# A change to a kernel

A Trainium2 kernel in raw Bass. Each change is traced through the code before it is run; then its result is given, and at the end why.

## The inputs

The reference program's inputs, by name, type and shape:

~~~text
L0_attn_x: float32 [16, 256, 128]
L0_attn_Wq: float32 [128, 128]
L0_attn_bq: float32 [128]
L0_attn_Wk: float32 [128, 128]
L0_attn_bk: float32 [128]
L0_attn_Wv: float32 [128, 128]
L0_attn_bv: float32 [128]
L0_ffn_wqkv: float32 [2, 128, 1536]
L0_ffn_q_scale: float32 [2, 64]
L0_ffn_k_scale: float32 [2, 64]
L0_ffn_wo: float32 [2, 512, 128]
L0_ffn_ln_g: float32 [2, 128]
L0_ffn_ln_b: float32 [2, 128]
L0_ffn_w1: float32 [2, 128, 682]
L0_ffn_b1: float32 [2, 682]
L0_ffn_w2: float32 [2, 341, 128]
L0_ffn_b2: float32 [2, 128]
L1_attn_W_kqv: float32 [128, 384]
L1_attn_m: float32 [16, 1, 1]
L1_ffn_Wg: float32 [8, 128]
L1_ffn_bg: float32 [8]
L1_ffn_W1: float32 [8, 64, 128]
L1_ffn_W2: float32 [8, 128, 64]
~~~

## The kernel

This version passes the check below. Parts that the changes do not touch are left out, as marked.

~~~python
import math
from contextlib import ExitStack
import numpy as np
import concourse.bass as bass
from concourse import mybir
F32 = mybir.dt.float32
ALU = mybir.AluOpType
ACT = mybir.ActivationFunctionType
AX = mybir.AxisListType
P = 128
SEQ = 256
TPS = SEQ // P
LANES = 4
BANK = 512
LN_EPS = 1e-5
LOWEST = -3.0e38
MASKED = -1.0e30
HEADS_A, HD_A = 16, 8
QUADS = HEADS_A // 4
ITERS = 6
HEADS_B, HD_B, WIN = 8, 64, 64
INNER = HEADS_B * HD_B
HID = 341
EXPERTS, RANK = 8, 64
# ... lines 25 to 30 stand in the diff
        for lane in range(LANES):
            for engine in ("pe", "act", "dve", "pool"):
                self.sems[lane, engine] = ctx.enter_context(nc.semaphore(f"{phase}_{engine}_lane{lane}"))
                self.count[lane, engine] = 0
    def of(self, lane):
        def did(name):
            engine = name.split(".")[0]
            self.count[lane, engine] += 1
            self.step[lane, name] = (self.sems[lane, engine], self.count[lane, engine])
            return self.sems[lane, engine], 1
        def at(name):
            return self.step[lane, name]
        return did, at
# ... lines 44 to 62 left out
def bc(ap, width):
    return ap.unsqueeze(len(ap.shape)).broadcast_to([*ap.shape, width])
def bass_four_blocks(nc, io):
# ... lines 66 to 68 left out
    top = ExitStack()
    with top:
        def sb(ctx, name, shape, dt=F32):
            return ctx.enter_context(nc.sbuf_tensor(name, shape, dt))
        psum = top.enter_context(nc.psum_tensor("psum", [P, 2 * LANES, BANK], F32))
        stream = sb(top, "stream", [P, n_tiles, P])
# ... lines 75 to 96 stand in the diff
            inv_c, scaled_inv_c = sb(a, "inv_c", [P, 1]), sb(a, "scaled_inv_c", [P, 1])
            peak_one = sb(a, "peak_one", [1, 1])
# ... lines 99 to 102 left out
            q_t = [sb(a, f"a_q{n}", [P, SEQ]) for n in range(LANES)]
# ... lines 104 to 106 left out
            small = [sb(a, f"a_small{n}", [P, 64]) for n in range(LANES)]
# ... lines 108 to 114 left out
            sp.dma_start(ident[:, :], io["ident"]).then_inc(*ident_load.one())
            x_load = []
            for g in range(0, n_tiles, TG):
# ... lines 118 to 124 stand in the diff
            n_norm = [0]
            def norm_step():
# ... lines 127 to 161 left out
            def pe_kern2(lane):
                did, at = one.of(lane)
                b0 = psum[:, 2 * lane, :]
                apart = state[lane][:, :, 0:P]
                exps = (turn[lane][:, 0:4 * P].rearrange("p (j m) -> p j m", j=4), raw[lane][:, 4:8, :])
                for b in range(lane, n_seq, LANES):
# ... lines 168 to 178 left out
                    for g in range(0, QUADS, 2):
# ... lines 180 to 182 left out
                        for h in range(2):
                            if g:
                                pe.wait_ge(*at(f"dve.colmax{h}"))
                            rows = slice(32 * (g + h), 32 * (g + h) + 32)
# ... lines 187 to 465 left out
            def dve_nystrom(lane):
# ... lines 467 to 471 left out
                for b in range(lane, n_seq, LANES):
# ... lines 473 to 484 left out
                    for g in range(QUADS):
# ... lines 486 to 540 left out
                        for i in range(TPS):
                            tokens = stream[:, TPS * b + i, :].rearrange("p (a c) -> p a c", c=32)
# ... lines 543 to 549 left out
            def pool_nystrom(lane):
                did, at = two_.of(lane)
                st, part, lin, diff, sep, turned, rows = views(lane)
# ... lines 553 to 583 left out
        wo = [sb(top, f"b_wo{n}", [P, INNER // P, P]) for n in range(2)]
        rope = [sb(top, f"b_rope{n}", [P, 4, TPS, HD_B]) for n in range(2)]
        band = sb(top, "b_band", [P, KEYS])
        minus_half = sb(top, "minus_half", [P, 2 * HEADS_B])
# ... lines 588 to 593 left out
        c_wq, c_wk = sb(top, "c_wq", [P, P]), sb(top, "c_wk", [P, P])
        c_wv = sb(top, "c_wv", [P, P])
        c_bias = sb(top, "c_bias", [P, HEADS_A, KEYS])
        d_wg, d_bg, d_order = (sb(top, f"d_{n}", [P, EXPERTS]) for n in ("wg", "bg", "order"))
        d_w1 = sb(top, "d_w1", [P, EXPERTS * RANK])
        d_w2 = sb(top, "d_w2", [P, EXPERTS * RANK // P, P])
# ... lines 600 to 610 stand in the diff
        x_out = [Loads(nc, top, f"store_lane{n}") for n in range(LANES)]
# ... lines 612 to 616 left out
        for n in range(2):
            sp.dma_start(rope[n][:, :, :, :], io["b_rope"]).then_inc(*b_load[n].one())
            for dst, src in ((wqkv[n][:, :], "b_wqkv"), (gain[n][:, :, :], "b_gain"), (wo[n][:, :, :], "b_wo"),
                             (f_w1[n][:, :], "f_w1"), (f_w2[n][:, :, :], "f_w2"), (f_b1[n][:, :, :], "f_b1"),
                             (f_b2[n][:, :], "f_b2"), (f_g[n][:, :], "f_g"), (f_b[n][:, :], "f_b")):
                sp.dma_start(dst, io[src][n]).then_inc(*b_load[n].one())
        for dst, src in ((slope[:, :], "c_slope"), (rel[:, :], "c_rel"), (causal[:, :], "c_causal"), (c_wq[:, :], "c_wq"),
                         (c_wk[:, :], "c_wk"), (c_wv[:, :], "c_wv"), (d_wg[:, :], "d_wg"), (d_bg[:, :], "d_bg"),
                         (d_order[:, :], "d_order"), (d_w1[:, :], "d_w1"), (d_w2[:, :, :], "d_w2")):
            sp.dma_start(dst, io[src]).then_inc(*cd_load.one())
        zeroed = top.enter_context(nc.semaphore("zeroed"))
        tables = top.enter_context(nc.semaphore("tables"))
# ... lines 629 to 641 stand in the diff
        SPANS_B, SPANS_C = [(0, P), (P + P - WIN, KEYS)], [(0, P), (P, KEYS)]
        def dve_stats(lane, src):
            did, at = seq.of(lane)
            stats_, mv, var, rs = norm_of(small[lane])
# ... lines 646 to 689 left out
        def pe_turn(lane, here):
# ... lines 691 to 693 left out
            mm.then_inc(*did("pe.turned"))
        def act_turn(lane, shift):
            did, at = seq.of(lane)
            dst, bank = feats[lane], psum[:, 2 * lane, :]
            act.wait_ge(*at("pe.turned"))
            if shift:
                act.activation(dst[0:64, :], bank[0:64, 0:SEQ], ACT.Copy)
                act.activation(dst[64:P, 1:SEQ], bank[64:P, 0:SEQ - 1], ACT.Copy).then_inc(*did("act.feat"))
            else:
                act.activation(dst[:, :], bank[:, 0:SEQ], ACT.Copy).then_inc(*did("act.feat"))
        def dve_peaks(lane, h, spans, bias, ex, sm):
# ... lines 705 to 719 stand in the diff
            pe.wait_ge(*at("act.feat"))
# ... lines 721 to 726 stand in the diff
                yield
# ... lines 728 to 898 stand in the diff
            yield
            pool.wait_ge(tables, layer + 1)
            for kind in range(2):
                for i in range(TPS):
                    sin = rope[layer][:, 2 * kind + 1, i, :].unsqueeze(1).broadcast_to([P, HEADS_B, HD_B])
                    pool.wait_ge(*at(f"act.copied{i}"))
                    pool.tensor_tensor(by_head(t2, i)[:, :, 0:hh], by_head(x_, i)[:, :, hh:], sin[:, :, 0:hh], ALU.mult)
                    pool.tensor_tensor(by_head(t2, i)[:, :, hh:], by_head(x_, i)[:, :, 0:hh], sin[:, :, hh:],
# ... lines 907 to 933 stand in the diff
            h_tok = work[lane][:, 0, 0:SEQ].rearrange("p (i d) -> p i d", i=TPS)
            gate = work[lane][:, 1, 0:3 * SEQ].rearrange("p (c t) -> p c t", c=3)
            normed_t = work[lane][:, 2, 0:SEQ]
# ... lines 937 to 965 left out
        def act_forward(lane, layer):
# ... lines 967 to 973 left out
            act.activation(h_tok, psum[:, 2 * lane + 1, 0:SEQ].rearrange("p (i d) -> p i d", i=TPS), ACT.Copy).then_inc(*did("act.h_tok"))
# ... lines 975 to 979 left out
            for c, (lo, n) in enumerate(CHUNKS):
# ... lines 981 to 986 stand in the diff
        def dve_forward(lane, layer, here):
            did, at = seq.of(lane)
            two = both(lane)
            gate = work[lane][:, 1, 0:3 * SEQ].rearrange("p (c t) -> p c t", c=3)
# ... lines 991 to 1011 left out
            dve.tensor_tensor(here, here, psum[:, 2 * lane + 1, 0:SEQ].rearrange("p (i d) -> p i d", i=TPS), ALU.add).then_inc(*did("dve.here"))
            yield
        def pool_forward(lane, layer, here):
# ... lines 1015 to 1017 left out
            pool.tensor_tensor(here, here, f_b2[layer][:, :].unsqueeze(1).broadcast_to([P, TPS, P]), ALU.add).then_inc(*did("pool.biased"))
            yield
            pool_rstd(lane)
            yield
# ... lines 1022 to 1028 stand in the diff
        def pe_causal(lane, here):
            did, at = seq.of(lane)
            b0, b1, hT = psum[:, 2 * lane, :], psum[:, 2 * lane + 1, :], feats[lane]
            q_t, k_t, rows, ex, exp_t = c_views(lane)
            pe.wait_ge(*at("dve.scaled"))
            pe_turn(lane, here)
# ... lines 1035 to 1060 stand in the diff
                        for n in range(3):
                            mm = pe.transpose(psum[:, 2 * lane + h, n * P:(n + 1) * P], ex[:, h, n * P:(n + 1) * P], ident[:, :])
                        mm.then_inc(*did(f"pe.turned{h}"))
# ... lines 1064 to 1159 stand in the diff
            by_tile = [work[lane][:, 2, 16 * n:16 * n + 16].rearrange("p (i e) -> p i e", i=TPS) for n in range(5)]
            by_row = [work[lane][:, 2, 128 + TPS * n:128 + TPS * (n + 1)] for n in range(5)]
            return hid, hid_t, by_tile, by_row
        def pe_experts(lane, here):
            did, at = seq.of(lane)
            b0, two, hT = psum[:, 2 * lane, :], both(lane), feats[lane]
# ... lines 1166 to 1194 left out
        def act_experts(lane):
# ... lines 1196 to 1199 left out
            yield
            act.wait_ge(*at("dve.gap"))
# ... lines 1202 to 1207 stand in the diff
            act.activation(hid_t[:, 0, :], psum[:, 2 * lane, :], ACT.Copy).then_inc(*did("act.half"))
            yield
            yield
        def dve_experts(lane, here):
# ... lines 1212 to 1215 left out
            def one_hot(dst, values, v):
                dve.tensor_tensor(dst, values, bc(v, EXPERTS), ALU.is_equal).then_inc(*did("dve.equal"))
# ... lines 1218 to 1339 left out
def layouts(inputs):
    a = {k: np.asarray(v) for k, v in inputs.items()}
    f = np.float32
    def rows(v):
        return np.ascontiguousarray(np.broadcast_to(v, (P, *v.shape)))
    t = {"x": a["L0_attn_x"], "ident": np.eye(P, dtype=f)}
# ... lines 1346 to 1352 stand in the diff
    t["b_wo"] = a["L0_ffn_wo"].reshape(2, INNER // P, P, P).transpose(0, 2, 1, 3)
    half = np.arange(0, HD_B, 2, dtype=f)
    inv_freq = (1.0 / f(10000.0) ** (half / f(HD_B))).astype(f)
# ... lines 1356 to 1360 left out
    scale = base[None, :] ** power[:, None]
    scale = np.concatenate([scale, scale], -1).astype(f)
    sign = np.concatenate([-np.ones(HD_B // 2), np.ones(HD_B // 2)]).astype(f)
    cos, sin = np.cos(freqs), np.sin(freqs) * sign
    rope = np.stack([cos * scale, sin * scale, cos / scale, sin / scale])
# ... lines 1366 to 1378 left out
    b1 = np.zeros((2, 2, 3 * P), f)
# ... lines 1380 to 1403 left out
~~~

## The check

Each version is built for the chip and then run in the instruction-level simulator with its race detector on. The run must end, and the outputs must be finite and agree with the reference within bounds. A version can fail by a data race, a semaphore race, a deadlock, NaN or inf, wrong values, a read of memory that it has not written, or a refusal by the build. The simulator fills memory that was never written with NaN and refuses most reads of bytes that still belong to an earlier tile.

## Change 1, to the kernel above

~~~diff
--- before.py
+++ after.py
@@ -25,6 +25,7 @@
 KEYS = 3 * P
 MW = P + HD_A
 SIGMA = 2.75 / 4.0
+LOG_AND_EXP = "natural_log_exp_and_others"
 class Signals:
     def __init__(self, nc, ctx, phase):
         self.sems, self.count, self.step = {}, {}, {}
@@ -75,22 +76,15 @@
         ident = sb(top, "ident", [P, P])
         ones = sb(top, "ones", [P, P])
         eps = sb(top, "eps", [P, 1])
-        head_mask = sb(top, "head_mask", [P, HEADS_A])
+        pick = sb(top, "pick", [P, 8])
         x_dram = io["x"].rearrange("b (i p) d -> p (b i) d", p=P)
         out_dram = io["out"].rearrange("b (i p) d -> p (b i) d", p=P)
         TG = min(8, n_tiles)
         def both(lane):
             return psum[:, 2 * lane:2 * lane + 2, :]
-        def diagonal(t):
-            flat = t.rearrange("p j c -> p (j c)")
-            return bass.AP(flat.tensor, flat.offset, [flat.ap[0], [32 + HD_A, 4], [1, HD_A]])
-        def separated(g, dst, src):
-            n = src.shape[1]
-            return dst, src.unsqueeze(1).broadcast_to([P, 4, n]), bc(head_mask[:, 4 * g:4 * g + 4], n)
         with ExitStack() as a:
             wq, wk, wv = sb(a, "a_wq", [P, P]), sb(a, "a_wk", [P, P]), sb(a, "a_wv", [P, P])
             bq, bk, bv = sb(a, "a_bq", [P, 1]), sb(a, "a_bk", [P, 1]), sb(a, "a_bv", [P, P])
-            pick = sb(a, "a_pick", [P, 8])
             kern2 = sb(a, "kern2", [P, n_seq * HEADS_A, P])
             colmax = sb(a, "colmax", [P, n_seq * QUADS])
             peak_row = sb(a, "peak_row", [1, P])
@@ -118,7 +112,7 @@
                 x_load.append(Loads(nc, top, f"load_x{g}"))
                 sp.dma_start(stream[:, g:g + TG, :], x_dram[:, g:g + TG, :]).then_inc(*x_load[-1].one())
             for dst, src in ((wq[:, :], "a_wq"), (wk[:, :], "a_wk"), (wv[:, :], "a_wv"), (bq[:, :], "a_bq"),
-                             (bk[:, :], "a_bk"), (bv[:, :], "a_bv"), (pick[:, :], "pick"), (head_mask[:, :], "head_mask")):
+                             (bk[:, :], "a_bk"), (bv[:, :], "a_bv"), (pick[:, :], "pick")):
                 sp.dma_start(dst, io[src]).then_inc(*a_load.one())
             norm_dve = top.enter_context(nc.semaphore("norm_dve"))
             norm_act = top.enter_context(nc.semaphore("norm_act"))
@@ -600,11 +594,11 @@
         x_buf = [sb(top, f"x{n}", [P, TPS, P]) for n in range(LANES)]
         feats = [sb(top, f"feat{n}", [P, SEQ]) for n in range(LANES)]
         work = [sb(top, f"work{n}", [P, 3, TPS * INNER]) for n in range(LANES)]
-        four = [sb(top, f"four{n}", [P, HEADS_B // 2, SEQ]) for n in range(LANES)]
-        eight = [sb(top, f"eight{n}", [P, 2, HEADS_B // 2, SEQ]) for n in range(LANES)]
-        o_more = [sb(top, f"o_more{n}", [P, 2, SEQ]) for n in range(LANES)]
-        small = [sb(top, f"small{n}", [P, 128]) for n in range(LANES)]
-        apart = [sb(top, f"apart{n}", [P, TPS, 4, 32]) for n in range(LANES)]
+        q_turn = [sb(top, f"q_turn{n}", [P, HEADS_B // 2, SEQ]) for n in range(LANES)]
+        k_turn = [sb(top, f"k_turn{n}", [P, HEADS_B // 2, SEQ]) for n in range(LANES)]
+        values = [sb(top, f"values{n}", [P, TPS, HEADS_B, HD_B + 1]) for n in range(LANES)]
+        c_values = [sb(top, f"c_values{n}", [P, TPS, HEADS_A, HD_A + 1]) for n in range(LANES)]
+        small = [sb(top, f"small{n}", [P, 160]) for n in range(LANES)]
         gain = [sb(top, f"b_gain{n}", [P, 4, HD_B]) for n in range(2)]
         slope, rel, causal = sb(top, "c_slope", [P, HEADS_A]), sb(top, "c_rel", [P, KEYS]), sb(top, "c_causal", [P, KEYS])
         x_in = [Loads(nc, top, f"load_x_lane{n}") for n in range(LANES)]
@@ -629,13 +623,15 @@
         dve.memset(minus_half[:, :], -0.5)
         for n in range(LANES):
             dve.memset(feats[n][64:P, 0:1], 0.0)
-            dve.memset(apart[n][:, :, :, :], 0.0)
-            mark = pool.memset(eight[n][:, :, :, :], 0.0)
+            dve.memset(values[n][:, :, :, HD_B:HD_B + 1], 1.0)
+            mark = pool.memset(c_values[n][:, :, :, HD_A:HD_A + 1], 1.0)
         mark.then_inc(zeroed, 1)
         dve.memset(small[0][:, 64:65], 0.0).then_inc(zeroed, 1)
         for engine in (pe, act, dve, pool):
             engine.wait_ge(zeroed, 2)
+        act.preload_act_table_set(LOG_AND_EXP)
         seq = Signals(nc, top, "seq")
+        head_of = lambda g, j: 8 * (g % 2) + 4 * (j // 2) + 2 * (g // 2) + j % 2
         norm_of = lambda sm: (sm[:, 64:76].rearrange("p (i s) -> p i s", i=TPS), sm[:, 76:80].rearrange("p (i s) -> p i s", i=TPS),
                               sm[:, 80:82], sm[:, 82:84])
         CHUNKS = [(0, P), (P, P), (2 * P, HID - 2 * P)]
@@ -705,15 +701,19 @@
             did, at = seq.of(lane)
             for i, (lo, hi) in enumerate(spans):
                 mark = dve.tensor_tensor_reduce(out=ex[:, lo:hi], in0=psum[:, 2 * lane + h, lo:hi], in1=bias[:, lo:hi], scale=1.0,
-                                                scalar=LOWEST, op0=ALU.add, op1=ALU.max, accum_out=sm[:, 8 * h + i:8 * h + i + 1])
+                                                scalar=LOWEST, op0=ALU.add, op1=ALU.max, accum_out=sm[:, 2 * h + i:2 * h + i + 1])
             mark.then_inc(*did(f"dve.peak{h}"))
+        def b_views(lane):
+            x_, t1, t2 = (work[lane][:, n, :].rearrange("p (i c) -> p i c", i=TPS) for n in range(3))
+            ex, et = (work[lane][:, n, 0:2 * KEYS].rearrange("p (h k) -> p h k", h=2) for n in range(2))
+            o_rows = work[lane][:, 2, :].rearrange("p (i c) -> p i c", i=TPS)
+            o_turn = work[lane][:, 0, :].rearrange("p (c t) -> p c t", c=4)
+            return x_, t1, t2, ex, et, o_rows, o_turn
         def pe_local(lane, layer, here):
             did, at = seq.of(lane)
-            hT, x_ = feats[lane], work[lane][:, 0, :].rearrange("p (i c) -> p i c", i=TPS)
-            v_sb = work[lane][:, 2, :].rearrange("p (i c) -> p i c", i=TPS)
-            et = work[lane][:, 1, 0:2 * KEYS].rearrange("p (h k) -> p h k", h=2)
-            ex = work[lane][:, 0, 0:2 * KEYS].rearrange("p (h k) -> p h k", h=2)
-            o_t = [work[lane][:, c, 2 * KEYS:2 * KEYS + SEQ] if c < 2 else o_more[lane][:, c - 2, :] for c in range(4)]
+            hT = feats[lane]
+            x_, t1, t2, ex, et, o_rows, o_turn = b_views(lane)
+            b0 = psum[:, 2 * lane, :]
             pe_turn(lane, here)
             yield
             pe.wait_ge(*b_load[layer].all())
@@ -721,6 +721,7 @@
             for kind in range(2):
                 if kind:
                     pe.wait_ge(*at("act.turned"))
+                    pe.wait_ge(*at("dve.turned"))
                 for i in range(TPS):
                     pe.matmul(psum[:, 2 * lane + i, :], hT[:, i * P:(i + 1) * P], wqkv[layer][:, kind * INNER:(kind + 1) * INNER],
                               start=True, stop=True).then_inc(*did(f"pe.projected{i}"))
@@ -728,171 +729,161 @@
                 yield
                 yield
                 for i in range(TPS):
-                    pe.wait_ge(*at(f"dve.roped{i}"))
+                    pe.wait_ge(*at(f"pool.roped{i}"))
                     for c in range(4):
                         mm = pe.transpose(psum[:, 2 * lane + i, c * P:(c + 1) * P], x_[:, i, c * P:(c + 1) * P], ident[:, :])
                     mm.then_inc(*did(f"pe.turned{i}"))
                 yield
             pe.wait_ge(*at("act.turned"))
+            pe.wait_ge(*at("dve.turned"))
             for i in range(TPS):
                 pe.matmul(psum[:, 2 * lane + i, :], hT[:, i * P:(i + 1) * P], wqkv[layer][:, 2 * INNER:3 * INNER],
                           start=True, stop=True).then_inc(*did(f"pe.projected{i}"))
             yield
             pe.wait_ge(*at("act.v"))
+            pe.wait_ge(*at("dve.v"))
             pe.wait_ge(*at("pool.gap"))
             for c in range(HEADS_B // 2):
+                if c:
+                    pe.wait_ge(*at("dve.o"))
+                for i, (lo, hi) in enumerate(SPANS_B):
+                    for h in range(2):
+                        rows = slice(64 * h, 64 * h + 64)
+                        mm = pe.matmul(psum[:, 2 * lane + h, lo:hi], q_turn[lane][rows, c, i * P:(i + 1) * P],
+                                       k_turn[lane][rows, c, i * (P - WIN):i * (P - WIN) + hi - lo], start=True, stop=True)
+                        if i:
+                            mm.then_inc(*did(f"pe.scored{h}"))
+                yield
                 for h in range(2):
-                    bank = psum[:, 2 * lane + h, :]
-                    if c:
-                        pe.wait_ge(*at(("act.o0", "dve.o1")[h]))
-                    pe.matmul(bank[:, 0:P], four[lane][:, c, 0:P], eight[lane][:, h, c, 0:P], start=True, stop=True)
-                    pe.matmul(bank[:, P + P - WIN:KEYS], four[lane][:, c, P:SEQ],
-                              eight[lane][:, h, c, P - WIN:SEQ], start=True, stop=True).then_inc(*did(f"pe.scored{h}"))
-                yield
-                yield
-                for h in range(2):
-                    pe.wait_ge(*at(("pool.weighed0", "dve.weighed1")[h]))
+                    pe.wait_ge(*at(f"act.exped{h}"))
                     for n in range(3):
                         mm = pe.transpose(psum[:, 2 * lane + h, n * P:(n + 1) * P], ex[:, h, n * P:(n + 1) * P], ident[:, :])
                     mm.then_inc(*did(f"pe.turned{h}"))
                 yield
+                pe.wait_ge(*at("act.et0"))
+                pe.wait_ge(*at("dve.et1"))
                 for h in range(2):
-                    bank, v_of = psum[:, 2 * lane + h, :], c * P + 64 * h
-                    pe.wait_ge(*at(("act.et0", "dve.et1")[h]))
-                    pe.matmul(bank[0:64, 0:SEQ], v_sb[:, 0, v_of:v_of + 64], et[:, h, 0:SEQ], start=True, stop=False)
-                    pe.matmul(bank[0:64, P:SEQ], v_sb[:, 1, v_of:v_of + 64], et[:, h, SEQ:KEYS], start=False,
-                              stop=True).then_inc(*did(f"pe.o{h}"))
-                yield
-            pe.wait_ge(*at("act.o0"))
-            pe.wait_ge(*at("dve.o1"))
+                    for i in range(TPS):
+                        out = b0[:, 65 * (2 * h + i):65 * (2 * h + i) + 65]
+                        mm = pe.matmul(out, et[:, h, i * P:(i + 1) * P], values[lane][:, 0, 2 * c + h, :], start=True, stop=(i == 0))
+                        if i:
+                            mm = pe.matmul(out, et[:, h, 2 * P:KEYS], values[lane][:, 1, 2 * c + h, :], start=False, stop=True)
+                mm.then_inc(*did("pe.o"))
+                yield
+            pe.wait_ge(*at("dve.o"))
             for i in range(TPS):
                 for c in range(4):
-                    mm = pe.matmul(psum[:, 2 * lane, i * P:(i + 1) * P], o_t[c][:, i * P:(i + 1) * P], wo[layer][:, c, :],
+                    mm = pe.transpose(psum[:, 2 * lane + i, c * P:(c + 1) * P], o_rows[:, i, c * P:(c + 1) * P], ident[:, :])
+                mm.then_inc(*did(f"pe.turned{i}"))
+            yield
+            pe.wait_ge(*at("act.o_turn"))
+            pe.wait_ge(*at("dve.o_turn"))
+            for i in range(TPS):
+                for c in range(4):
+                    mm = pe.matmul(b0[:, i * P:(i + 1) * P], o_turn[:, c, i * P:(i + 1) * P], wo[layer][:, c, :],
                                    start=(c == 0), stop=(c == 3))
             mm.then_inc(*did("pe.wo"))
             yield
         def act_local(lane, layer):
             did, at = seq.of(lane)
-            x_, t1, v_sb = (work[lane][:, n, :].rearrange("p (i c) -> p i c", i=TPS) for n in range(3))
-            et = work[lane][:, 1, 0:2 * KEYS].rearrange("p (h k) -> p h k", h=2)
-            ex = work[lane][:, 0, 0:2 * KEYS].rearrange("p (h k) -> p h k", h=2)
-            o_t = [work[lane][:, c, 2 * KEYS:2 * KEYS + SEQ] if c < 2 else o_more[lane][:, c - 2, :] for c in range(4)]
+            x_, t1, t2, ex, et, o_rows, o_turn = b_views(lane)
             sm = small[lane]
+            quarters = lambda bank: bank.rearrange("p (c t) -> p c t", c=4)
             act_turn(lane, True)
             yield
             for kind in range(2):
                 for i in range(TPS):
                     act.wait_ge(*at(f"pe.projected{i}"))
                     act.activation(x_[:, i, :], psum[:, 2 * lane + i, :], ACT.Copy).then_inc(*did(f"act.copied{i}"))
-                    act.wait_ge(*at(f"act.copied{i}"))
-                    act.activation(t1[:, i, :], x_[:, i, :], ACT.Square).then_inc(*did(f"act.squared{i}"))
-                yield
-                yield
-                yield
-                for i in range(TPS):
-                    act.wait_ge(*at(f"pe.turned{i}"))
-                    source = psum[:, 2 * lane + i, :].rearrange("p (c t) -> p c t", c=4)
-                    if kind == 0:
-                        mark = act.activation(four[lane][:, :, i * P:(i + 1) * P], source, ACT.Copy)
-                    else:
-                        for h in range(2):
-                            half = slice(64 * h, 64 * h + 64)
-                            mark = act.activation(eight[lane][half, h, :, i * P:(i + 1) * P], source[half], ACT.Copy)
-                mark.then_inc(*did("act.turned"))
-                yield
-            for i in range(TPS):
-                act.wait_ge(*at(f"pe.projected{i}"))
-                mark = act.activation(v_sb[:, i, :], psum[:, 2 * lane + i, :], ACT.Copy)
-            mark.then_inc(*did("act.v"))
+                    act.activation(t1[:, i, :], psum[:, 2 * lane + i, :], ACT.Square).then_inc(*did(f"act.squared{i}"))
+                yield
+                act.wait_ge(*at("dve.clipped"))
+                act.activation(sm[:, 128:144], sm[:, 16:32], ACT.Ln).then_inc(*did("act.log"))
+                act.wait_ge(*at("act.log"))
+                norms = (sm[:, 96:112], sm[:, 32:48])[kind]
+                act.activation(norms, sm[:, 128:144], ACT.Exp, scale=-0.5).then_inc(*did("act.norm"))
+                yield
+                yield
+                act.wait_ge(*at("pe.turned0"))
+                act.activation((q_turn, k_turn)[kind][lane][:, :, 0:P], quarters(psum[:, 2 * lane, :]), ACT.Copy).then_inc(*did("act.turned"))
+                yield
+            act.wait_ge(*at("pe.projected0"))
+            act.activation(values[lane][:, 0, :, 0:HD_B], psum[:, 2 * lane, :].rearrange("p (h d) -> p h d", d=HD_B),
+                           ACT.Copy).then_inc(*did("act.v"))
             yield
             for c in range(HEADS_B // 2):
                 for h in range(2):
                     eights = sm[:, 48:64].rearrange("p (i h) -> p h i", i=TPS)[:, 2 * c + h, :]
-                    act.wait_ge(*at(f"dve.negated{h}"))
+                    act.wait_ge(*at("dve.negated"))
                     for i, (lo, hi) in enumerate(SPANS_B):
-                        mark = act.activation(ex[:, h, lo:hi], ex[:, h, lo:hi], ACT.Exp, bias=sm[:, 8 * h + 2 + i:8 * h + 3 + i],
-                                              scale=eights[:, i:i + 1], accum_out=sm[:, 8 * h + 6 + i:8 * h + 7 + i])
+                        mark = act.activation(ex[:, h, lo:hi], ex[:, h, lo:hi], ACT.Exp, bias=sm[:, 4 + 2 * h + i:5 + 2 * h + i],
+                                              scale=eights[:, i:i + 1])
                     mark.then_inc(*did(f"act.exped{h}"))
-                yield
                 yield
                 act.wait_ge(*at("pe.turned0"))
                 act.activation(et[:, 0, :], psum[:, 2 * lane, 0:KEYS], ACT.Copy).then_inc(*did("act.et0"))
                 yield
-                act.wait_ge(*at("pe.o0"))
-                act.activation(o_t[c][0:64, :], psum[0:64, 2 * lane, 0:SEQ], ACT.Copy).then_inc(*did("act.o0"))
-                yield
+                yield
+            act.wait_ge(*at("pe.turned0"))
+            act.activation(o_turn[:, :, 0:P], quarters(psum[:, 2 * lane, :]), ACT.Copy).then_inc(*did("act.o_turn"))
+            yield
             yield
         def dve_local(lane, layer, here):
             did, at = seq.of(lane)
-            x_, t1, t2 = (work[lane][:, n, :].rearrange("p (i c) -> p i c", i=TPS) for n in range(3))
-            et = work[lane][:, 1, 0:2 * KEYS].rearrange("p (h k) -> p h k", h=2)
-            ex = work[lane][:, 0, 0:2 * KEYS].rearrange("p (h k) -> p h k", h=2)
-            o_t = [work[lane][:, c, 2 * KEYS:2 * KEYS + SEQ] if c < 2 else o_more[lane][:, c - 2, :] for c in range(4)]
-            sm = small[lane]
-            by_head = lambda t, i: t[:, i, :].rearrange("p (h d) -> p h d", d=HD_B)
-            yield
-            dve.wait_ge(tables, layer + 1)
+            x_, t1, t2, ex, et, o_rows, o_turn = b_views(lane)
+            sm, b0, b1 = small[lane], psum[:, 2 * lane, :], psum[:, 2 * lane + 1, :]
+            quarters = lambda bank: bank.rearrange("p (c t) -> p c t", c=4)
+            yield
             for kind in range(2):
                 yield
                 for i in range(TPS):
-                    own = slice(HEADS_B * i, HEADS_B * (i + 1))
-                    ss = sm[:, 16:32][:, own]
-                    cos = rope[layer][:, 2 * kind, i, :].unsqueeze(1).broadcast_to([P, HEADS_B, HD_B])
                     dve.wait_ge(*at(f"act.squared{i}"))
-                    dve.tensor_reduce(out=ss, in_=by_head(t1, i), axis=AX.X, op=ALU.add).then_inc(*did("dve.ss"))
-                    dve.wait_ge(*at("dve.ss"))
-                    dve.tensor_scalar(ss, ss, 1e-24, None, ALU.max).then_inc(*did(f"dve.clipped{i}"))
-                    dve.tensor_tensor(by_head(t1, i), by_head(x_, i), cos, ALU.mult).then_inc(*did(f"dve.cosed{i}"))
-                yield
-                for i in range(TPS):
-                    own = slice(HEADS_B * i, HEADS_B * (i + 1))
-                    rn = (sm[:, 96:112], sm[:, 32:48])[kind][:, own]
-                    dve.wait_ge(*at(f"pool.sined{i}"))
-                    dve.wait_ge(*at(f"dve.cosed{i}"))
-                    mark = dve.tensor_tensor(x_[:, i, :], t1[:, i, :], t2[:, i, :], ALU.add)
-                    if kind == 0:
-                        mark.then_inc(*did(f"dve.roped{i}"))
-                        dve.wait_ge(*at(f"pool.norm{i}"))
-                        dve.tensor_scalar(sm[:, 112:128][:, own], rn, -8.0, None, ALU.mult)
-                        dve.tensor_scalar(sm[:, 48:64][:, own], rn, 8.0, None, ALU.mult).then_inc(*did("dve.q_scaled"))
-                    else:
-                        mark.then_inc(*did("dve.sum"))
-                        dve.wait_ge(*at(f"pool.norm{i}"))
-                        dve.wait_ge(*at("dve.sum"))
-                        dve.tensor_tensor(by_head(x_, i), by_head(x_, i), bc(rn, HD_B), ALU.mult).then_inc(*did(f"dve.roped{i}"))
-                yield
-                yield
+                    mark = dve.tensor_reduce(out=sm[:, 16 + HEADS_B * i:16 + HEADS_B * (i + 1)], axis=AX.X, op=ALU.add,
+                                             in_=t1[:, i, :].rearrange("p (h d) -> p h d", d=HD_B))
+                mark.then_inc(*did("dve.ss"))
+                dve.wait_ge(*at("dve.ss"))
+                dve.tensor_scalar(sm[:, 16:32], sm[:, 16:32], 1e-24, None, ALU.max).then_inc(*did("dve.clipped"))
+                yield
+                if kind == 0:
+                    dve.wait_ge(*at("act.norm"))
+                    dve.tensor_scalar(sm[:, 112:128], sm[:, 96:112], -8.0, None, ALU.mult)
+                    dve.tensor_scalar(sm[:, 48:64], sm[:, 96:112], 8.0, None, ALU.mult).then_inc(*did("dve.q_scaled"))
+                yield
+                dve.wait_ge(*at("pe.turned1"))
+                dve.tensor_copy((q_turn, k_turn)[kind][lane][:, :, P:SEQ], quarters(b1)).then_inc(*did("dve.turned"))
+                yield
+            dve.wait_ge(*at("pe.projected1"))
+            dve.tensor_copy(values[lane][:, 1, :, 0:HD_B], b1.rearrange("p (h d) -> p h d", d=HD_B)).then_inc(*did("dve.v"))
+            dve.wait_ge(*at("dve.q_scaled"))
             yield
             for c in range(HEADS_B // 2):
                 for h in range(2):
-                    minus = sm[:, 112:128].rearrange("p (i h) -> p h i", i=TPS)[:, 2 * c + h, :]
                     dve.wait_ge(*at(f"pe.scored{h}"))
                     dve_peaks(lane, h, SPANS_B, band, ex[:, h, :], sm)
-                    dve.wait_ge(*at(f"dve.peak{h}"))
-                    dve.tensor_tensor(sm[:, 8 * h + 2:8 * h + 4], sm[:, 8 * h:8 * h + 2], minus, ALU.mult).then_inc(*did(f"dve.negated{h}"))
-                yield
-                for h in range(2):
-                    inv = sm[:, 8 * h + 4:8 * h + 6]
-                    dve.wait_ge(*at(f"act.exped{h}"))
-                    dve.reciprocal(inv, sm[:, 8 * h + 6:8 * h + 8]).then_inc(*did(f"dve.inv{h}"))
-                dve.wait_ge(*at("dve.inv1"))
-                for i, (lo, hi) in enumerate(SPANS_B):
-                    mark = dve.tensor_scalar(ex[:, 1, lo:hi], ex[:, 1, lo:hi], inv[:, i:i + 1], None, ALU.mult)
-                mark.then_inc(*did("dve.weighed1"))
+                minus = sm[:, 112:128].rearrange("p (i h) -> p h i", i=TPS)[:, 2 * c:2 * c + 2, :]
+                pair = lambda lo: sm[:, lo:lo + 4].rearrange("p (h i) -> p h i", h=2)
+                dve.wait_ge(*at("dve.peak1"))
+                dve.tensor_tensor(pair(4), pair(0), minus, ALU.mult).then_inc(*did("dve.negated"))
                 yield
                 dve.wait_ge(*at("pe.turned1"))
-                dve.tensor_copy(et[:, 1, :], psum[:, 2 * lane + 1, 0:KEYS]).then_inc(*did("dve.et1"))
-                yield
-                dve.wait_ge(*at("pe.o1"))
-                dve.tensor_copy(o_t[c][64:P, :], psum[0:64, 2 * lane + 1, 0:SEQ]).then_inc(*did("dve.o1"))
-                yield
+                dve.tensor_copy(et[:, 1, :], b1[:, 0:KEYS]).then_inc(*did("dve.et1"))
+                yield
+                dve.wait_ge(*at("pe.o"))
+                o = b0[:, 0:260].rearrange("p (h i e) -> p h i e", h=2, i=2)
+                dve.reciprocal(pair(8), o[:, :, :, HD_B]).then_inc(*did("dve.inv"))
+                dve.wait_ge(*at("dve.inv"))
+                dve.tensor_tensor(o_rows[:, :, c * P:(c + 1) * P].rearrange("p i (h d) -> p h i d", h=2), o[:, :, :, 0:HD_B],
+                                  bc(pair(8), HD_B), ALU.mult).then_inc(*did("dve.o"))
+                yield
+            dve.wait_ge(*at("pe.turned1"))
+            dve.tensor_copy(o_turn[:, :, P:SEQ], quarters(b1)).then_inc(*did("dve.o_turn"))
+            yield
             dve.wait_ge(*at("pe.wo"))
-            dve.tensor_tensor(here, here, psum[:, 2 * lane, 0:SEQ].rearrange("p (i d) -> p i d", i=TPS), ALU.add).then_inc(*did("dve.here"))
+            dve.tensor_tensor(here, here, b0[:, 0:SEQ].rearrange("p (i d) -> p i d", i=TPS), ALU.add).then_inc(*did("dve.here"))
             yield
         def pool_local(lane, layer):
             did, at = seq.of(lane)
-            x_, t1, t2 = (work[lane][:, n, :].rearrange("p (i c) -> p i c", i=TPS) for n in range(3))
-            ex = work[lane][:, 0, 0:2 * KEYS].rearrange("p (h k) -> p h k", h=2)
+            x_, t1, t2, ex, et, o_rows, o_turn = b_views(lane)
             sm = small[lane]
             by_head = lambda t, i: t[:, i, :].rearrange("p (h d) -> p h d", d=HD_B)
             hh = HD_B // 2
@@ -907,27 +898,29 @@
                                        ALU.mult).then_inc(*did(f"pool.sined{i}"))
                 yield
                 for i in range(TPS):
-                    own = slice(HEADS_B * i, HEADS_B * (i + 1))
-                    pool.wait_ge(*at(f"dve.clipped{i}"))
-                    pool.tensor_tensor((sm[:, 96:112], sm[:, 32:48])[kind][:, own], sm[:, 16:32][:, own], minus_half[:, 0:HEADS_B],
-                                       ALU.pow).then_inc(*did(f"pool.norm{i}"))
-                yield
+                    cos = rope[layer][:, 2 * kind, i, :].unsqueeze(1).broadcast_to([P, HEADS_B, HD_B])
+                    pool.wait_ge(*at(f"pool.sined{i}"))
+                    pool.tensor_tensor(by_head(x_, i), by_head(x_, i), cos, ALU.mult).then_inc(*did(f"pool.cosed{i}"))
+                yield
+                for i in range(TPS):
+                    pool.wait_ge(*at(f"pool.cosed{i}"))
+                    mark = pool.tensor_tensor(x_[:, i, :], x_[:, i, :], t2[:, i, :], ALU.add)
+                    if kind == 0:
+                        mark.then_inc(*did(f"pool.roped{i}"))
+                    else:
+                        mark.then_inc(*did("pool.sum"))
+                        pool.wait_ge(*at("act.norm"))
+                        pool.wait_ge(*at("pool.sum"))
+                        pool.tensor_tensor(by_head(x_, i), by_head(x_, i), bc(sm[:, 32 + HEADS_B * i:32 + HEADS_B * (i + 1)], HD_B),
+                                           ALU.mult).then_inc(*did(f"pool.roped{i}"))
                 yield
                 yield
             for i in range(TPS):
                 pool.wait_ge(*at(f"pe.turned{i}"))
             pool.memset(ex[:, :, P:2 * P - WIN], 0.0).then_inc(*did("pool.gap"))
             yield
-            for c in range(HEADS_B // 2):
-                yield
-                pool.wait_ge(*at("dve.inv0"))
-                for i, (lo, hi) in enumerate(SPANS_B):
-                    mark = pool.tensor_scalar(ex[:, 0, lo:hi], ex[:, 0, lo:hi], sm[:, 4 + i:5 + i], None, ALU.mult)
-                mark.then_inc(*did("pool.weighed0"))
-                yield
-                yield
-                yield
-            yield
+            for _ in range(3 * (HEADS_B // 2) + 2):
+                yield
         def pe_forward(lane, layer, here):
             did, at = seq.of(lane)
             b0, b1, two = psum[:, 2 * lane, :], psum[:, 2 * lane + 1, :], both(lane)
@@ -981,6 +974,7 @@
                 mark = act.activation(gate[0:n, c, :], two[0:n, c // 2, (c % 2) * SEQ:(c % 2) * SEQ + SEQ], ACT.Gelu,
                                       bias=f_b1[layer][0:n, 1, c:c + 1])
             mark.then_inc(*did("act.gated"))
+            act.preload_act_table_set(LOG_AND_EXP)
             yield
             yield
             yield
@@ -1022,7 +1016,7 @@
             for _ in range(5):
                 yield
         def c_views(lane):
-            q_t, k_t, rows = (work[lane][0:n, i, 2 * KEYS:2 * KEYS + SEQ] for i, n in enumerate((P, P, 32)))
+            q_t, k_t, rows = (work[lane][:, i, 2 * KEYS:2 * KEYS + SEQ] for i in range(3))
             ex = work[lane][:, 0, 0:2 * KEYS].rearrange("p (h k) -> p h k", h=2)
             exp_t = work[lane][:, 1:3, 0:2 * KEYS].rearrange("p n (h k) -> p n h k", h=2)
             return q_t, k_t, rows, ex, exp_t
@@ -1035,26 +1029,30 @@
             yield
             pe.wait_ge(*cd_load.all())
             pe.wait_ge(*at("act.feat"))
+            pe.matmul(b1[:, 0:SEQ], c_wq[:, :], hT[:, :], start=True, stop=True)
+            pe.matmul(b1[:, SEQ:2 * SEQ], c_wk[:, :], hT[:, :], start=True, stop=True).then_inc(*did("pe.qk"))
             for i in range(TPS):
                 mm = pe.matmul(b0[:, P * i:P * (i + 1)], hT[:, i * P:(i + 1) * P], c_wv[:, :], start=True, stop=True)
             mm.then_inc(*did("pe.v"))
             yield
-            pe.wait_ge(*at("dve.v_all"))
-            pe.matmul(b0[:, 0:SEQ], c_wq[:, :], hT[:, :], start=True, stop=True)
-            pe.matmul(b0[:, SEQ:2 * SEQ], c_wk[:, :], hT[:, :], start=True, stop=True).then_inc(*did("pe.qk"))
-            yield
+            yield
+            pe.wait_ge(*at("act.q"))
+            pe.wait_ge(*at("pool.apart"))
+            pe.wait_ge(*at("dve.c_values"))
             for g in range(QUADS):
-                pe.wait_ge(*at("pool.sep"))
                 for c in range(2):
-                    for h in range(2):
-                        bank = psum[:, 2 * lane + h, :]
-                        if c:
-                            pe.wait_ge(*at(("act.et0", "dve.et1")[h]))
-                        elif g:
-                            pe.wait_ge(*at("dve.written"))
-                        pe.matmul(bank[:, 0:P], q_t[:, 0:P], four[lane][:, 2 * c + h, 0:P], start=True, stop=True)
-                        pe.matmul(bank[:, P:KEYS], q_t[:, P:SEQ], four[lane][:, 2 * c + h, 0:SEQ], start=True,
-                                  stop=True).then_inc(*did(f"pe.scored{h}"))
+                    if c:
+                        pe.wait_ge(*at("act.et0"))
+                        pe.wait_ge(*at("dve.et1"))
+                    elif g:
+                        pe.wait_ge(*at("dve.written"))
+                    for i, (lo, hi) in enumerate(SPANS_C):
+                        for h in range(2):
+                            part_of = slice(32 * (2 * (g % 2) + h), 32 * (2 * (g % 2) + h) + 32)
+                            mm = pe.matmul(psum[:, 2 * lane + h, lo:hi], q_t[part_of, i * P:(i + 1) * P],
+                                           k_turn[lane][part_of, 2 * (g // 2) + c, 0:hi - lo], start=True, stop=True)
+                            if i:
+                                mm.then_inc(*did(f"pe.scored{h}"))
                     yield
                     for h in range(2):
                         pe.wait_ge(*at(f"act.exped{h}"))
@@ -1064,96 +1062,92 @@
                     yield
                 pe.wait_ge(*at("act.et0"))
                 pe.wait_ge(*at("dve.et1"))
-                for j in range(4):
-                    e = exp_t[:, j // 2, j % 2, :]
-                    pe.matmul(b0[0:32, 0:SEQ], apart[lane][:, 0, j, :], e[:, 0:SEQ], start=(j == 0), stop=False)
-                    mm = pe.matmul(b0[0:32, P:SEQ], apart[lane][:, 1, j, :], e[:, SEQ:KEYS], start=False, stop=(j == 3))
+                for i in range(TPS):
+                    for j in range(4):
+                        mm = pe.matmul(b0[32 * j:32 * j + 9, i * P:SEQ], c_values[lane][:, i, head_of(g, j), :],
+                                       exp_t[:, j % 2, j // 2, 2 * P * i:2 * P * i + SEQ - P * i], start=(i == 0), stop=(i == 1))
                 mm.then_inc(*did("pe.pv"))
                 yield
                 pe.wait_ge(*at("act.rows"))
                 for i in range(TPS):
-                    mm = pe.transpose(b1[:, 32 * i:32 * i + 32], rows[:, i * P:(i + 1) * P], ident[0:32, 0:32])
+                    mm = pe.transpose(b1[:, i * P:(i + 1) * P], rows[:, i * P:(i + 1) * P], ident[:, :])
                 mm.then_inc(*did("pe.rows"))
                 yield
         def act_causal(lane):
             did, at = seq.of(lane)
-            sm, b0 = small[lane], psum[:, 2 * lane, :]
+            sm, b0, b1 = small[lane], psum[:, 2 * lane, :], psum[:, 2 * lane + 1, :]
             q_t, k_t, rows, ex, exp_t = c_views(lane)
-            sums = sm[:, 16:24].rearrange("p (i j) -> p i j", i=TPS)
             act_turn(lane, False)
             yield
-            yield
             act.wait_ge(*at("pe.qk"))
-            act.activation(q_t, b0[:, 0:SEQ], ACT.Copy, scale=1.0 / math.sqrt(P))
-            act.activation(k_t, b0[:, SEQ:2 * SEQ], ACT.Copy).then_inc(*did("act.qk"))
+            act.activation(k_t, b1[:, SEQ:2 * SEQ], ACT.Copy).then_inc(*did("act.k"))
+            act.activation(q_t, b1[:, 0:SEQ], ACT.Copy, scale=1.0 / math.sqrt(P)).then_inc(*did("act.q"))
+            yield
+            yield
+            for g in range(QUADS):
+                for c in range(2):
+                    act.wait_ge(*at("dve.negated"))
+                    for h in range(2):
+                        for i, (lo, hi) in enumerate(SPANS_C):
+                            mark = act.activation(ex[:, h, lo:hi], ex[:, h, lo:hi], ACT.Exp, bias=sm[:, 4 + 2 * h + i:5 + 2 * h + i],
+                                                  scale=1.0)
+                        mark.then_inc(*did(f"act.exped{h}"))
+                    yield
+                    act.wait_ge(*at("pe.turned0"))
+                    act.activation(exp_t[:, c, 0, :], b0[:, 0:KEYS], ACT.Copy).then_inc(*did("act.et0"))
+                    yield
+                act.wait_ge(*at("pe.pv"))
+                act.activation(rows, b0[:, 0:SEQ], ACT.Copy).then_inc(*did("act.rows"))
+                yield
+                yield
+        def dve_causal(lane, here):
+            did, at = seq.of(lane)
+            sm, b0, b1 = small[lane], psum[:, 2 * lane, :], psum[:, 2 * lane + 1, :]
+            q_t, k_t, rows, ex, exp_t = c_views(lane)
+            inv = sm[:, 8:16]
+            yield
+            dve.wait_ge(*at("pe.v"))
+            for i in range(TPS):
+                mark = dve.tensor_copy(c_values[lane][:, i, :, 0:HD_A], b0[:, i * P:(i + 1) * P].rearrange("p (h d) -> p h d", d=HD_A))
+            mark.then_inc(*did("dve.c_values"))
+            dve.wait_ge(tables, 3)
+            yield
             yield
             for g in range(QUADS):
                 for c in range(2):
                     for h in range(2):
-                        act.wait_ge(*at(f"dve.negated{h}"))
-                        for i, (lo, hi) in enumerate(SPANS_C):
-                            mark = act.activation(ex[:, h, lo:hi], ex[:, h, lo:hi], ACT.Exp, bias=sm[:, 8 * h + 2 + i:8 * h + 3 + i],
-                                                  scale=1.0, accum_out=sums[:, i, 2 * c + h:2 * c + h + 1])
-                        mark.then_inc(*did(f"act.exped{h}"))
-                    yield
-                    act.wait_ge(*at("pe.turned0"))
-                    act.activation(exp_t[:, c, 0, :], b0[:, 0:KEYS], ACT.Copy).then_inc(*did("act.et0"))
-                    yield
-                act.wait_ge(*at("pe.pv"))
-                act.activation(rows, b0[0:32, 0:SEQ], ACT.Copy).then_inc(*did("act.rows"))
-                yield
-                yield
-        def dve_causal(lane, here):
-            did, at = seq.of(lane)
-            sm, b0, b1 = small[lane], psum[:, 2 * lane, :], psum[:, 2 * lane + 1, :]
-            q_t, k_t, rows, ex, exp_t = c_views(lane)
-            inv = sm[:, 24:32]
-            yield
-            dve.wait_ge(*at("pe.v"))
-            dve.tensor_copy(here, b0[:, 0:SEQ].rearrange("p (i c) -> p i c", i=TPS)).then_inc(*did("dve.v_all"))
-            dve.wait_ge(tables, 3)
-            yield
-            dve.wait_ge(*at("dve.v_all"))
-            yield
-            for g in range(QUADS):
-                for i in range(TPS):
-                    dve.tensor_copy(diagonal(apart[lane][:, i, :, :]),
-                                    here[:, i, 32 * g:32 * g + 32].rearrange("p (j d) -> p j d", j=4))
-                for c in range(2):
-                    for h in range(2):
                         dve.wait_ge(*at(f"pe.scored{h}"))
-                        dve_peaks(lane, h, SPANS_C, c_bias[:, 4 * g + 2 * c + h, :], ex[:, h, :], sm)
-                        dve.wait_ge(*at(f"dve.peak{h}"))
-                        dve.tensor_scalar(sm[:, 8 * h + 2:8 * h + 4], sm[:, 8 * h:8 * h + 2], -1.0, None,
-                                          ALU.mult).then_inc(*did(f"dve.negated{h}"))
+                        dve_peaks(lane, h, SPANS_C, c_bias[:, head_of(g, 2 * h + c), :], ex[:, h, :], sm)
+                    dve.wait_ge(*at("dve.peak1"))
+                    dve.tensor_scalar(sm[:, 4:8], sm[:, 0:4], -1.0, None, ALU.mult).then_inc(*did("dve.negated"))
                     yield
                     dve.wait_ge(*at("pe.turned1"))
                     dve.tensor_copy(exp_t[:, c, 1, :], b1[:, 0:KEYS]).then_inc(*did("dve.et1"))
                     yield
-                dve.wait_ge(*at("act.exped1"))
-                dve.reciprocal(inv, sm[:, 16:24]).then_inc(*did("dve.inv"))
                 yield
                 dve.wait_ge(*at("pe.rows"))
+                x = b1[:, 0:SEQ].rearrange("p (n e) -> p n e", e=32)
+                dve.reciprocal(inv, x[:, :, HD_A]).then_inc(*did("dve.inv"))
                 dve.wait_ge(*at("dve.inv"))
-                dve.tensor_tensor(here[:, :, 32 * g:32 * g + 32].rearrange("p i (j d) -> p i j d", d=HD_A),
-                                  b1[:, 0:64].rearrange("p (i j d) -> p i j d", i=TPS, j=4),
-                                  bc(inv.rearrange("p (i j) -> p i j", i=TPS), HD_A), ALU.mult).then_inc(*did("dve.written"))
+                for i in range(TPS):
+                    tokens = here[:, i, :].rearrange("p (a c) -> p a c", c=32)
+                    column = 16 * (g // 2)
+                    mark = dve.tensor_tensor(
+                        tokens[:, 2 * (g % 2):2 * (g % 2) + 2, column:column + 16].rearrange("p k (j d) -> p k j d", d=HD_A),
+                        x[:, 4 * i:4 * i + 4, 0:HD_A].rearrange("p (k j) d -> p k j d", k=2),
+                        bc(inv[:, 4 * i:4 * i + 4].rearrange("p (k j) -> p k j", k=2), HD_A), ALU.mult)
+                mark.then_inc(*did("dve.written"))
                 yield
         def pool_causal(lane):
             did, at = seq.of(lane)
             q_t, k_t, rows, ex, exp_t = c_views(lane)
             yield
-            yield
-            pool.wait_ge(*at("act.qk"))
-            pool.tensor_tensor(*separated(0, four[lane][:, :, :], k_t), ALU.mult).then_inc(*did("pool.sep"))
-            yield
-            for g in range(QUADS):
-                for _ in range(4):
-                    yield
-                if g < QUADS - 1:
-                    pool.wait_ge(*at("pe.pv"))
-                    pool.tensor_tensor(*separated(g + 1, four[lane][:, :, :], k_t), ALU.mult).then_inc(*did("pool.sep"))
-                yield
+            pool.wait_ge(*at("act.k"))
+            pool.tensor_tensor(k_turn[lane][:, :, :], k_t.unsqueeze(1).broadcast_to([P, 4, SEQ]), bc(pick[:, 0:4], SEQ),
+                               ALU.mult).then_inc(*did("pool.apart"))
+            yield
+            yield
+            for _ in range(6 * QUADS):
                 yield
         def d_views(lane):
             hid, hid_t = (work[lane][:, n, :].rearrange("p (i c) -> p i c", i=TPS) for n in range(2))
@@ -1202,6 +1196,7 @@
             act.activation(e_, gap, ACT.Exp).then_inc(*did("act.e"))
             act.wait_ge(*at("pe.hid"))
             act.activation(hid, both(lane), ACT.Gelu).then_inc(*did("act.hid"))
+            act.preload_act_table_set(LOG_AND_EXP)
             yield
             yield
             act.wait_ge(*at("pe.hid_t"))
@@ -1346,7 +1341,6 @@
     t["a_wq"], t["a_wk"], t["a_wv"] = a["L0_attn_Wq"].T, a["L0_attn_Wk"].T, a["L0_attn_Wv"].T
     t["a_bq"], t["a_bk"] = a["L0_attn_bq"][:, None], a["L0_attn_bk"][:, None]
     t["a_bv"] = rows(a["L0_attn_bv"])
-    t["head_mask"] = np.repeat(np.eye(HEADS_A, dtype=f), HD_A, axis=0)
     in_row = (np.arange(P)[:, None] % 32) // HD_A == np.arange(4)[None]
     t["pick"] = np.concatenate([in_row, 0.5 * in_row], 1).astype(f)
     t["b_wqkv"] = a["L0_ffn_wqkv"]
~~~

### Trace

1. The diff in order.
- Constants and phase A: `LOG_AND_EXP` is new. `pick` moves to `top`; `head_mask`, `diagonal` and `separated` go, with one load.
- Lane buffers: `four`, `eight`, `o_more` and `apart` go. `q_turn`, `k_turn`, `values` and `c_values` come, and `small` is 160 wide.
- Set-up: memsets of the ones columns, a table preload, and `head_of`.
- `dve_peaks`: peaks at `sm[2h+i]`. `b_views` is new.
- `pe_local`, `act_local`, `dve_local`, `pool_local`: Square reads PSUM, the norm moves to ACT, rope moves to Pool, sums come from a ones column in bank `2*lane`, and the outputs are transposed.
- `act_forward`, `act_experts`: a preload after each Gelu.
- Causal functions: 32-row score matmuls, 9-row outputs, and full `rows`.
- `layouts`: the `head_mask` entry goes.

2. Space. The old per-lane set is 4096+8192+2048+512+1024 = 15872 bytes per partition. The new set is 4096+4096+4160+1152+640 = 14144. It shrinks, so space closes.

3. Ones columns. Are `values[..., 64]` and `c_values[..., 8]` written before use? The DVE and Pool memsets come before their last memsets, which increment `zeroed`, and PE, ACT, DVE and Pool each wait for `zeroed` at 2. Later copies write only `0:HD_B` and `0:HD_A`. Closed.

4. Rounds, counted by yields in the local block. PE projects at round 1, transposes at 4, projects again at 5, transposes at 8, and projects V at 9. The c loop runs 10 to 21, the output transposes are at 22, and `wo` is at 23. ACT has copies at 1 and 5, log at 2 and 6, turned at 4 and 8, and V at 9. DVE has clipped at 2 and 6, scaling at 3, and turned at 4 and 8. Pool has sined at 1 and 5, cosed at 2 and 6, roped at 3 and 7, gap at 9, then 14 yields. All end together, and each `at(...)` names a signal already emitted, given DVE before ACT within a round as the old exp code needed too.

5. Projection banks, kind 0. ACT emits per i: `act.activation(x_[:, i, :], psum[:, 2 * lane + i, :], ACT.Copy)` as `act.copied{i}`, then `act.activation(t1[:, i, :], psum[:, 2 * lane + i, :], ACT.Square)` as `act.squared{i}`. If the lane's ACT semaphore stands at n, copied0 = n+1, squared0 = n+2, copied1 = n+3, squared1 = n+4. Before, Square read `x_` in SBUF; now it reads the bank.

6. Who orders PE's next write to that bank? PE waits `pe.wait_ge(*at(f"pool.roped{i}"))`, then transposes into `psum[:, 2 * lane + i, ...]`. `pool.roped1` in kind 0 follows `pool.cosed1`, then `pool.sined1`, then `act.copied1` at n+3. For i=0 the n+3 wait also proves squared0, so bank `2*lane` is safe. For i=1 nothing reaches n+4: the branch `if kind == 0: mark.then_inc(...)` skips `pool.wait_ge(*at("act.norm"))`. The removed `pool.wait_ge(*at(f"dve.clipped{i}"))` and PE's removed wait on `dve.roped{i}` used to carry the Square. So bank `2*lane+1` is read by Square and written by PE with no edge inside the lane.

7. Does kind 1 share this? There Pool waits `act.norm`, which follows `act.log`, `dve.clipped`, `dve.ss` and squared1. Closed for kind 1.

8. Can another lane supply the missing edge in kind 0? If lanes run in step, Pool's sined work of lanes 1 to 3 waits on later ACT copies, which covers lanes 0 to 2. Lane 3 comes last: after its copied1, neither Pool nor PE waits on ACT before its round-4 transposes. A stagger of lanes could cover it, since PE would wait on another lane's later ACT work. The driver is in the lines left out. By time, Pool needs several 512-element passes after copied1, so a real overlap is unlikely, but an ordering detector does not go by duration. The Trainium skill's PSUM page wants engines semaphore-guarded by bank and quadrant.

9. Norm values. `act.log` reads `sm[16:32]` after `dve.clipped`; Exp with scale -0.5 gives the inverse root. DVE waits `act.norm` before scaling and `dve.q_scaled` before reading `minus`. ACT reads `eights` after `dve.negated`, later on the DVE queue. Regions 96:112, 112:128 and 128:144 are disjoint. Closed.

10. Local attention. `q_turn[rows, c]` takes rows 64h for head 2c+h. For i=1, keys 64:256 land in columns 192:384, and the gap 128:192 is zeroed by Pool after both `pe.turned`. Two row tiles might collide in one bank, but h selects the bank, so each bank keeps one row tile. Closed. Outputs at 65*(2h+i) end at 260 and each accumulation group finishes before the next `start=True`. The clearing of written-bits therefore harms none.

11. Reuse in the c loop. Bank 1 is rewritten after `dve.et1`, bank 0 after `dve.o`. `ex` is rewritten after `pe.scored`, which follows the transposes on PE. `o_turn` overwrites slot 0 after the last `pe.turned`. DVE's lost `tables` wait is reached through Pool's wait, `pool.gap`, and `pe.scored`. Closed.

12. Causal head map. Row block a = 2(g%2)+h and slot 2(g//2)+c give head 4a+2(g//2)+c = 8(g%2)+4h+2(g//2)+c. `head_of(g, 2h+c)` gives the same, and PV reads `exp_t[:, j % 2, j // 2]`, so c=j%2 and h=j//2. For g=3, h=1, c=1 the head is 15. The output slice a, column 16*(g//2)+8c, matches. Closed.

13. Causal banks. PE waits `act.q`, `pool.apart`, `dve.c_values` before scores; `act.q` also covers `act.k`. PV writes nine partitions per quadrant, for j=0..3 at 0/32/64/96. Could the 128-partition copy into `rows` read unwritten PSUM? The preceding transposes wrote `b0[:, 0:384]` on all partitions, so stale finite values remain and only columns 0:9 of each 32 are used. The next scores wait `dve.written`, after `act.rows`. Yields are six per g on all engines. Closed.

14. Operands. DVE's normalising product has one PSUM input, one SBUF input and three free dimensions. Pool touches only SBUF. The preload name is a set that the ScalarE page lists with exp and ln; the builder's handling of it is not printed.

15. Weighing. The values, shapes and space agree. The one fault found is bank `2*lane+1` in kind 0: the Square read has lost every edge to PE's transpose write. It is certain within a lane and could be hidden only by interleaving in omitted lines. In-step lanes leave lane 3 exposed. The forecast is a data race, with real doubt over that cover.

Verdict before the run: it fails with a data race (chance of passing: 42 in 100).

### Result

The version passed the check.

## Why change 1 passed

A near version failed with a data race:

~~~text
RaceCondition: Single-core race (core 0)
READ(work0) without proper synchronization with prior op WRITE(work0) which is Activation instruction #2244, but this READ is only synchronized with Activation instructions through #2243.
Prior Instruction I-20753 : ACT Activation out=[dt.float32@work0_set+768:[[3072, 128], [1, 256]]] in=[dt.float32@psum_set+512:[[4096, 128], [1, 256]], 0, 0.08838834764831843, 0] func=ActivationFunctionType.Copy  update:S[seq_act_lane0]++1
[cut]
~~~

From that version to this one:

~~~diff
--- before.py
+++ after.py
@@ -26,4 +26,5 @@
 MW = P + HD_A
 SIGMA = 2.75 / 4.0
+LOG_AND_EXP = "natural_log_exp_and_others"
 class Signals:
     def __init__(self, nc, ctx, phase):
@@ -629,4 +630,5 @@
         for engine in (pe, act, dve, pool):
             engine.wait_ge(zeroed, 2)
+        act.preload_act_table_set(LOG_AND_EXP)
         seq = Signals(nc, top, "seq")
         head_of = lambda g, j: 8 * (g % 2) + 4 * (j // 2) + 2 * (g // 2) + j % 2
@@ -973,4 +975,5 @@
                                       bias=f_b1[layer][0:n, 1, c:c + 1])
             mark.then_inc(*did("act.gated"))
+            act.preload_act_table_set(LOG_AND_EXP)
             yield
             yield
@@ -1034,4 +1037,5 @@
             yield
             yield
+            pe.wait_ge(*at("act.q"))
             pe.wait_ge(*at("pool.apart"))
             pe.wait_ge(*at("dve.c_values"))
@@ -1193,4 +1197,5 @@
             act.wait_ge(*at("pe.hid"))
             act.activation(hid, both(lane), ACT.Gelu).then_inc(*did("act.hid"))
+            act.preload_act_table_set(LOG_AND_EXP)
             yield
             yield
~~~

The easiest place to break is the causal score matmul. ACT writes two views of `work`, `k_t` first with `act.k`, then `q_t` with `act.q`. Pool waits only for `act.k` before it builds `k_turn`, so `pool.apart` proves the K copy and nothing later. PE reads both `k_turn` and `q_t[part_of, ...]`. The Q copy is covered by the separate line `pe.wait_ge(*at("act.q"))`.

The near version lacks that line. Its message names a READ of `work0` against ACT instruction #2244, synchronised only through #2243. The printed instruction I-20753 writes `work0_set+768` from `psum_set+512` with scale 0.08838834764831843. These are `q_t` (slot 0, from 2 * KEYS = 768), bank 1, and 1/sqrt(128). #2243 is likely the K copy. The reader is not named; it is likely the score matmul.

The rule comes from the message: a wait covers an engine only through the increment it reaches. The Trainium skill's PSUM page agrees that updates attached to an engine instruction fire on its completion. In the passing kernel before the change, one `act.qk` followed both copies, and the Pool wait on it carried both. The added preloads do not order this read.

The trace in hindsight. The forecast was wrong. Step 13 did close the real risk, quoting `act.q` and noting that it also covers `act.k`. It gave this one clause, did not say that `pool.apart` covers only K, and did not name it as the line that decides.

Steps 8 and 15 made a verdict from "In-step lanes leave lane 3 exposed". In-step lanes were assumed. Step 8 itself had found that waits for another lane's later ACT work can cover the Square read. That left a possible race, not one shown by the printed lines, and it should have stayed a doubt beside the closed steps.

The passing version has the same lines: `act.squared1` in kind 0 has no edge to PE's transpose inside its lane. The detector reported nothing there. The printed code does not show what orders the pair, and the simulator pass does not settle it for the chip. The recounts of space (15872 to 14144 bytes), 14 yields and head indices hold.

To carry over. When one signal after two copies is split into two, check each consumer of each copy: a wait chained through another engine on the first signal does not cover the second copy.
